# A change to a kernel

A Trainium2 kernel in raw Bass. Each change is traced through the code before it is run; then its result is given, and at the end why.

## The inputs

From the reference program:

~~~python
kernel_name = 'mk_conv_seq_d4_conv_nchw16_r4_045031'
~~~

The reference program's inputs, by name, type and shape:

~~~text
x: float32 [16, 16, 32, 32]
L0_conv_pn_g: float32 [1024]
L0_conv_pn_b: float32 [1024]
L0_conv_Wqk_p: float32 [1024, 2048]
L0_conv_Wv_p: float32 [1024, 1024]
L0_conv_conv_p_w: float32 [128, 1, 3, 3]
L0_conv_conv_p_b: float32 [128]
L0_conv_Wout_p: float32 [1024, 1024]
L0_conv_pln_g: float32 [1024]
L0_conv_pln_b: float32 [1024]
L0_conv_Wqk_w: float32 [1024, 2048]
L0_conv_wn_g: float32 [16384]
L0_conv_wn_b: float32 [16384]
L0_conv_Wv_w: float32 [16384, 1024]
L0_conv_conv_w_w: float32 [128, 1, 3, 3]
L0_conv_conv_w_b: float32 [128]
L0_conv_Wout_w: float32 [1024, 16384]
L1_conv_w1: float32 [16, 16, 3, 3]
L1_conv_b1: float32 [16]
L1_conv_w2: float32 [16, 16, 3, 3]
L1_conv_b2: float32 [16]
L2_conv_w1: float32 [16, 16, 3, 3]
L2_conv_b1: float32 [16]
L2_conv_w2: float32 [16, 16, 3, 3]
L2_conv_b2: float32 [16]
L3_conv_alpha_param: float32 []
L3_conv_beta_param: float32 []
~~~

## The kernel

This version passes the check below. Parts that the changes do not touch are left out, as marked.

~~~python
from contextlib import ExitStack
import concourse.bass as bass
from concourse import mybir
F32 = mybir.dt.float32
ALU = mybir.AluOpType
ACT = mybir.ActivationFunctionType
AX = mybir.AxisListType
P = 128
B, C, S = 16, 16, 32
HEADS = 8
PS = 8
PPW = S // PS
TOK = B * PPW * PPW
PD = PS * PS * C
WD = S * S * C
DH = PD // HEADS
KC = PD // P
TT = TOK // P
NBLK = TT * HEADS
BL = B // TT
G = 4
RG = S // G
WP = S + 2
ROWF = WP * B
ROW = S * B
NSLOT = 4
SLOTF = KC * 1024
HALFF = SLOTF // 2
PREFIX = ["q", "V0", "V1", "V2", "V3", "V4", "k", "V5", "V6", "V7", "v", "wq", "V8", "V9", "wk", "V10", "o",
          "V11", "V12", "V13", "V14", "V15"]
NV = WD // P // KC
NO = WD // 1024
STEPS = 10
NCH = 4
CC = C // NCH
EARLY = 24
SLOTS = STEPS * NCH
LOOP_FROM = NCH + 3
LOOPS = (SLOTS + 1 - LOOP_FROM) // NCH
LOOP_END = LOOP_FROM + NCH * LOOPS
LN_EPS, D_EPS, DT = 1e-5, 1e-6, 0.01
LN2 = 0.6931471805599453
NCONV = 4
WS = 2
EDGES = (0, 6, 12, 18, 24, 28, 32)
SLOTS_OF = tuple(e // WS for e in EDGES[1:])
WAVES = len(SLOTS_OF)
NPIECE = 4
QUAD = 32
# ... lines 50 to 58 left out
def halo_rows(eng, copy, shifts, w, layer, source, waits, halo_sem):
    a_, b_ = columns(w, layer)
    src, halo = source
# ... lines 62 to 65 left out
    for dw in shifts:
        copy(halo[dw * QUAD:(dw + 1) * QUAD, 1:G, at], cols(slice(P - QUAD, P), 0, G - 1, dw)).then_inc(halo_sem, 1)
    for n, dw in enumerate(shifts):
        eng.wait_ge(halo_sem, (w * NCONV + layer) * 2 * len(shifts) + n + 1)
        copy(halo[dw * QUAD:dw * QUAD + C, 0:G - 1, at], cols(slice(0, C), 1, G, dw)).then_inc(halo_sem, 1)
def parts(x):
    return [(2, S)] if x < NCH - 1 else [(2, S // 2 + 1), (S // 2 + 1, S)]
def early_columns(half):
    return (EARLY, S) if half else (0, EARLY)
def conv_done(w, layer):
# ... lines 76 to 82 stand in the diff
    _at += _w
NPARAM = _at
UX = ((1, "SV"), (-1, "-SV"))
UY = ((0, "2DV"), (1, "DV"), (-1, "DV"))
UXY = ((2, "DS"), (1, "2DS"), (-1, "-2DS"), (-2, "-DS"))
UYY = ((0, "6DD"), (1, "4DD"), (-1, "4DD"), (2, "DD"), (-2, "DD"))
UXX = ((0, "-2SS"), (2, "SS"), (-2, "SS"))
# ... lines 90 to 100 stand in the diff
        def sem(name):
            return ctx.enter_context(nc.semaphore(name))
        ring = sb("ring", NSLOT * SLOTF)
        prm = sb("prm", NPARAM)
        ones = sb("ones", P)
        xw = sb("xw", P * B + B)
        xa = sb("xa", G * ROWF)
        reg_a = sb("reg_a", 2048)
# ... lines 109 to 113 left out
        reg_g = sb("reg_g", 2048)
        small = sb("small", 896)
        bank = ctx.enter_context(nc.psum_tensor("bank", [P, 8, 512], F32))
        def par(name):
            a, b = COL[name]
            return prm[:, a:b]
        ident = par("ident")
        slot = [ring[:, r * SLOTF:(r + 1) * SLOTF].rearrange("p (k n) -> p k n", k=KC) for r in range(NSLOT)]
        half = [ring[:, r * HALFF:(r + 1) * HALFF].rearrange("p (k n) -> p k n", k=KC) for r in range(2 * NSLOT)]
# ... lines 123 to 134 left out
        xa4 = xa[:, :].rearrange("p (g w b) -> p g w b", g=G, b=B)
# ... lines 136 to 146 left out
        logit, lmax, wexp, wwt, omd, fct, line, ds, nds = (sm(2) for _ in range(9))
        eps_ln = sm(1)
        dst = sm(TOK // 4)
        dt_ab, five_ab, ten_ab = (sm(2) for _ in range(3))
        neg_b, mid = (sm(1) for _ in range(2))
# ... lines 152 to 176 stand in the diff
        def halo_waits(w, layer):
            if layer == 0:
# ... lines 179 to 182 left out
        def arena(cols):
            la[0] += cols
            return ring[:, la[0] - cols:la[0]]
        u = [reg_a[:, x * ROWF:(x + 1) * ROWF] for x in range(3)] + [reg_g[:, 0:ROWF]]
        u3 = lambda c: u[c].rearrange("p (w b) -> p w b", b=B)
# ... lines 188 to 210 stand in the diff
        k1 = len(PREFIX)
        thin_kinds = [kind for kind in PREFIX if kind[0] in "Vw"]
        U_W = 2 * (max(thin_kinds.index("wq"), thin_kinds.index("wk")) + 1)
        U_V = 2 * len(thin_kinds)
        U_ALL = U_V + 2 * NO
        def released(k, h):
            kind = PREFIX[k] if k < k1 else None
# ... lines 218 to 221 left out
            return pe["slot_used"], 2 * (thin_kinds.index(kind) if kind else len(thin_kinds) + k - k1) + h + 1
        @block.sync
# ... lines 224 to 242 stand in the diff
                        src = contiguous(wv_w[int(kind[1:])], h)
                    sp.dma_start(half[2 * (k % NSLOT) + h], src).then_inc(ld_half[2 * (k % NSLOT) + h], 16)
            for s_ in range(NO - 1):
                r = (k1 + s_) % NSLOT
                for h in range(2):
                    sp.wait_ge(*released(k1 + s_ - NSLOT, h))
                    sp.dma_start(half[2 * r + h], contiguous(wout_w[s_], h)).then_inc(ld_half[2 * r + h], 16)
            r = (k1 + NO - 1) % NSLOT
            for n in range(NPIECE):
                if n % 2 == 0:
                    sp.wait_ge(*released(k1 + NO - 1 - NSLOT, n // 2))
# ... lines 254 to 287 stand in the diff
                    at_ = slice(0 if a_ == 2 else (a_ - 1) * B, ROW if b_ == S else (b_ - 1) * B)
                    sp.dma_start(out[x * P:(x + 1) * P, at_], x3[:, x, at_]).then_inc(st_out, 16)
            sp.wait_ge(st_out, 16 * (NCH + 1))
        @block.tensor
        def _(te):
# ... lines 293 to 295 left out
            def project_t(k, first, between={}):
                for h in range(HEADS):
# ... lines 298 to 304 left out
                    for c in range(KC):
                        if first == 0 and h == 0:
                            te.wait_ge(ac["fl"], c + 1)
                        ins = te.matmul(bank[:, 4 + n % 2, (h % 2) * TOK:(h % 2 + 1) * TOK],
# ... lines 309 to 312 left out
            def thin(k, lhs, b_, n0, start, stop, pieces=False, inside=None):
                for c in range(KC):
# ... lines 315 to 320 left out
                    for j in range(4):
                        ins = te.matmul(bank[32 * j:32 * j + 32, b_, n0:n0 + 256], lhs(c),
# ... lines 323 to 409 left out
            for n in range(4):
# ... lines 411 to 415 left out
                for c in range(HEADS):
                    ins = te.matmul(bank[:, 4 + n % 2, :], pf_t[:, t * HEADS + c, :],
# ... lines 418 to 424 left out
            def conv(w, layer):
                a_, b_ = columns(w, layer)
                src, halo = halo_source(layer)
# ... lines 428 to 443 left out
                te.wait_ge(ve["halo"], 4 * (w * NCONV + layer + 1))
                te.matmul(out_(0, G - 1), hmats[0:6 * C, layer, :], halo[0:6 * C, 0:G - 1, a_ * B:b_ * B],
                          start=False, stop=True, skip_group_check=True)
                te.matmul(out_(G - 1, G), hmats[0:6 * C, layer + NCONV, :], halo[0:6 * C, G - 1, a_ * B:b_ * B],
                          start=False, stop=True, skip_group_check=True).then_inc(pe["conv"], 1)
            for s_ in range(NO):
# ... lines 450 to 512 stand in the diff
                              start=True, stop=True).then_inc(pe["edge"], 1)
        @block.vector
        def _(v):
            n_order = [0]
            def then(ins):
                n_order[0] += 1
                ins.then_inc(ve["order"], 1)
                v.wait_ge(ve["order"], n_order[0])
# ... lines 521 to 528 left out
            for w2 in range(2):
                ins = v.tensor_reduce(reg_g[:, w2 * 256:(w2 + 1) * 256],
# ... lines 531 to 650 left out
            v.wait_ge(po["zero"], 1)
            for t in range(TT):
                tr = reg_b[:, 1024 * (1 - t):1024 * (2 - t)].rearrange("p (w n) -> p w n", n=32)
                then(v.transpose(tr, rows[:, t, :].rearrange("p (r w c) -> p w r c", r=2, w=S)))
# ... lines 655 to 660 stand in the diff
                then(v.tensor_scalar(w0[:, h * P:(h + 1) * P], wv_s[:, h * P:(h + 1) * P], nds[:, h:h + 1], None, ALU.mult))
            then(v.transpose(t1, wv_s))
            then(v.transpose(t2, w0))
            r3 = lambda a: a.rearrange("p (k b) -> p k b", b=2 * B)
            cb = lambda n: par(n).unsqueeze(2).to_broadcast([P, KC, 2 * B])
            then(v.tensor_tensor(r3(t1), r3(t1), cb("cw_w"), ALU.mult))
# ... lines 667 to 672 stand in the diff
                xv = xa4[:, :, 1 + a_:1 + b_, :]
                v.scalar_tensor_tensor(
                    xv, bank[:, layer % 2, 0:G * (b_ - a_) * B].rearrange("p (g w b) -> p g w b", g=G, b=B),
                    par("conv_b")[:, layer:layer + 1], xv, ALU.add, ALU.add).then_inc(ve["conv"], 1)
# ... lines 677 to 682 left out
            v.tensor_tensor(mid, five_ab[:, 0:1], five_ab[:, 1:2], ALU.add).then_inc(ve["scales"], 1)
            def halo_and_conv(w, layer):
                halo_rows(v, v.tensor_copy, (1, 2), w, layer, halo_source(layer), halo_waits(w, layer), ve["halo"])
                if layer % 2:
                    conv(w, layer)
            for s_ in range(NO):
# ... lines 689 to 692 left out
                v.wait_ge(pe["slot_used"], U_V + 2 * (s_ + 1))
                tr = reg_b[:, 1024 + 256 * m:1024 + 256 * (m + 1)]
                v.transpose(tr, bank[:, 4 + m, 0:256]).then_inc(ve["bank_turn"], 1)
                v.wait_ge(ve["bank_turn"], s_ + NSLOT + 1)
                xv = xa4[:, :, 1 + WS * s_:1 + WS * (s_ + 1), :]
                got = tr.rearrange("p (g w b) -> p g w b", g=G, b=2 * B)[:, :, :, 0:B]
# ... lines 699 to 749 stand in the diff
                x3c = x3[:, x, :].rearrange("p (w b) -> p w b", b=B)
                for n, (a_, b_) in enumerate(parts(x)):
                    v.wait_ge(pe["edge"], x + n + 1)
                    got = bank[:, EDGE_BANK[x] + n, 0:(b_ - a_) * B].rearrange("p (w b) -> p w b", b=B)
                    inner = x3c[:, a_ - 1:b_ - 1, :]
                    v.scalar_tensor_tensor(inner, got, 0.7, inner, ALU.mult, ALU.add).then_inc(ve["fin"], 1)
                    w0, w1 = (0 if a_ == 2 else S - 1), (S if b_ == S else 1)
                    step, from_ = max(w1 - w0 - 1, 1), (b_ - a_ - 1 if a_ > 2 else 0)
# ... lines 758 to 769 left out
        def _(a):
# ... lines 771 to 826 left out
            for w, layer in CONV_ORDER:
# ... lines 828 to 832 left out
                a.wait_ge(pe["conv"], w * NCONV + layer + 1)
                a.activation(xb4[:, :, 1 + a_:1 + b_, :],
                             bank[:, layer % 2, 0:G * (b_ - a_) * B].rearrange("p (g w b) -> p g w b", g=G, b=B),
                             ACT.Relu, bias=par("conv_b")[:, layer:layer + 1]).then_inc(ac["conv"], 1)
            def slot_step(k, q, new, old):
# ... lines 838 to 874 stand in the diff
                slot_step(k, k % 2, True, k > 1)
            with a.Fori(1, LOOPS + 1) as i:
# ... lines 877 to 881 left out
        def _(p):
            p.memset(xa[:, :], 0.0).then_inc(po["zero"], 1)
            p.wait_ge(pe["scores"], 4)
            p.memset(reg_d[:, :], 0.0).then_inc(po["zero"], 1)
# ... lines 886 to 941 stand in the diff
    dv = np.eye(S, k=1) - np.eye(S, k=-1)
    edge = np.eye(S)
    edge[0], edge[S - 1] = edge[1], edge[S - 2]
    ops = {"SV": sv / 8, "DV": dv / 8, "SS": sv @ sv / 64, "DS": dv @ sv / 64, "DD": dv @ dv / 64}
# ... lines 946 to 952 stand in the diff
    import concourse.bacc as bacc
    from concourse.bass_utils import run_bass_kernel_spmd
# ... lines 955 to 957 left out
    x8 = x.reshape(TT, BL, C, PPW, PS, PPW, PS)
    d["x_patch"] = x8.transpose(4, 6, 2, 0, 5, 3, 1).reshape(P, KC * TOK)
# ... lines 960 to 966 stand in the diff
    d["wout_w"] = by_slot.transpose(6, 0, 2, 1, 4, 3, 7, 5, 8).reshape(NO, P, SLOTF)
# ... lines 968 to 975 stand in the diff
    cols = {
        "pn_g": L0["pn_g"].reshape(P, KC), "pn_b": L0["pn_b"].reshape(P, KC),
# ... lines 978 to 982 left out
        "conv_b": np.tile(conv_b.T, (RG, 1)),
        "alpha": np.broadcast_to(a["L3_conv_alpha_param"].reshape(1, 1), (P, 1)),
# ... lines 985 to 1002 stand in the diff
    y = r.results[0]["out"].reshape(C, S, S, B)
    return np.ascontiguousarray(y.transpose(3, 0, 1, 2))
~~~

## The check

Each version is built for the chip and then run in the instruction-level simulator with its race detector on. The run must end, and the outputs must be finite and agree with the reference within bounds. A version can fail by a data race, a semaphore race, a deadlock, NaN or inf, wrong values, a read of memory that it has not written, or a refusal by the build. The simulator fills memory that was never written with NaN and refuses most reads of bytes that still belong to an earlier tile.

## Change 1, to the kernel above

~~~diff
--- before.py
+++ after.py
@@ -76,7 +76,7 @@
     return w * NCONV // 2 + layer // 2 + 1
 PARAMS = [("pn_g", KC), ("pn_b", KC), ("pln_g", KC), ("pln_b", KC), ("wn_g", P), ("wn_b", P),
           ("cp_w", 9), ("cp_b", 1), ("cw_w", KC), ("cw_b", KC), ("conv_b", NCONV), ("alpha", 1), ("beta", 1),
-          ("ident", P), ("mask", P), ("pool", P)]
+          ("ident", P), ("mask", P), ("pool", P), ("even", 1), ("odd", 1)]
 COL, _at = {}, 0
 for _n, _w in PARAMS:
     COL[_n] = (_at, _at + _w)
@@ -90,11 +90,13 @@
 MATS = ["SV", "-SV", "DV", "2DV", "SS", "-2SS", "DS", "2DS", "-2DS", "-DS", "DD", "4DD", "6DD"]
 NF = (S - 2) * B
 EDGE_BANK = (3, 4, 0, 1)
-NVM = 2 * len(MATS) * S
+MIXED, OUTER, STEP = 2, 3, 7
+ONE, MINUS_TWO, ALPHA, BETA = range(2 * len(MATS), 2 * len(MATS) + 4)
+NVM = (BETA + 1) * S
 TURNS = NCH - 1
-U_PIECES = 1 + 2 * TURNS
+SEL = 2 * S - RG
 def build(nc, x_patch, x_window, x_conv, params, wqk_p, wv_p, wout_p, wqk_w, wv_w, wout_w,
-          conv_band, conv_halo, vmats, edge, image, out):
+          conv_band, conv_halo, vmats, edge, select, image, out):
     with ExitStack() as ctx:
         def sb(name, cols):
             return ctx.enter_context(nc.sbuf_tensor(name, [P, cols], F32))
@@ -152,25 +154,29 @@
         wft = sm(KC * 2 * B)
         ld_patch, ld_prm, ld_win, ld_img = sem("ld_patch"), sem("ld_prm"), sem("ld_win"), sem("ld_img")
         ld_half = [sem(f"ld_half{r}") for r in range(2 * NSLOT)]
-        ld_band, ld_vm, ld_edge = sem("ld_band"), sem("ld_vm"), sem("ld_edge")
+        ld_band, ld_vm, ld_edge, ld_sel = sem("ld_band"), sem("ld_vm"), sem("ld_edge"), sem("ld_sel")
         pe = {n: sem("pe_" + n) for n in (
             "slot_used", "patch_mean", "patch_var", "win_mean", "pool", "win_var", "pl_mean", "pl_var", "qkv",
-            "scores", "vt", "pt", "attn", "out", "ds", "conv", "fld1", "fld2", "fldxy", "edge")}
+            "scores", "vt", "pt", "attn", "out", "ds", "conv", "fld1", "fld2", "fldxy", "step", "hn", "edge", "chunk")}
         ve = {n: sem("ve_" + n) for n in (
             "order", "consts", "patch_centred", "fl", "pool_sums", "win_sums", "win_centred", "win_sq_sums", "xw", "pl_sums",
             "pl_sq_sums", "pln", "negmax", "prob", "pf", "dsl", "stage", "conv", "bank_turn", "img",
-            "clip1", "clipxy", "clip2", "slope", "outer", "cross", "kh", "diff", "clipd", "u", "scales", "fin", "halo")}
+            "clip1", "clipxy", "clip2", "slope", "outer", "khk", "khh", "clipd", "u", "scales", "mats", "fin", "halo", "u_in", "band")}
         ac = {n: sem("ac_" + n) for n in (
             "order", "patch_sq", "patch_std", "fl", "win_sq", "win_std", "pl_std", "qkv", "vt", "exp", "pt", "rows",
-            "wwk", "wv", "conv", "p2", "sqr", "sqxy", "lnw", "psq", "w15", "lnd", "inv", "end_k", "up_h", "ends", "x3", "halo")}
-        po = {n: sem("po_" + n) for n in ("zero", "bandz", "padz", "cxy", "m", "num", "absum", "hn", "pad")}
-        st_image = [sem(f"st_image{h}") for h in range(2)]
-        ld_u, ld_turn = [sem(f"ld_u{c}") for c in range(NCH)], [sem(f"ld_turn{c}") for c in range(NCH)]
+            "wwk", "wv", "conv", "p2", "sqr", "sqxy", "lnw", "psq", "w15", "lnk", "lnh", "invk", "invh", "low_h", "clip_h", "x3",
+            "halo", "u_in")}
+        po = {n: sem("po_" + n) for n in ("zero", "bandz", "padz", "cxy", "m", "num", "cross", "clip_k", "pad")}
+        st_image, ld_u = sem("st_image"), [sem(f"ld_u{c}") for c in range(NCH)]
+        ld_turn = [[sem(f"ld_turn{t}_{c}") for c in range(NCH)] for t in range(1, NCH)]
         ld_last, st_out = [sem(f"ld_last{n}") for n in range(NPIECE)], sem("st_out")
         block = ctx.enter_context(nc.Block())
         CB = (RG + 2) * C
         bands = reg_c[:, 0:3 * NCONV * CB].rearrange("p (m n) -> p m n", n=CB)
         hmats = xw[:, 0:2 * NCONV * P].rearrange("p (m n) -> p m n", n=P)
+        NB, NH = 3 * NCONV * 3 * C, NCONV * C
+        band_in, halo_in = reg_g[:, 0:NB], reg_g[0:6 * C, NB:NB + NH].rearrange("p (m n) -> p m n", n=C)
+        band_of = [reg_g[:, 640 + n * NB:640 + (n + 1) * NB] for n in range(2)]
         halo_of = {0: reg_e[:, :].rearrange("p (g n) -> p g n", g=G), 1: reg_f[:, :].rearrange("p (g n) -> p g n", g=G)}
         def halo_source(layer):
             return (xa4, halo_of[0]) if layer % 2 == 0 else (xb4, halo_of[1])
@@ -188,23 +194,20 @@
         x3 = arena(NCH * ROW).rearrange("p (x n) -> p x n", x=NCH)
         edge_m = arena(P)
         dual = lambda cols: [arena(cols) for _ in range(2)]
-        vm = arena(NVM)
+        vm, sel = arena(NVM), arena(C * SEL)
         turned = arena(TURNS * NCH * ROWF).rearrange("p (t c n) -> p t c n", t=TURNS, c=NCH)
         u_in = lambda c: u[c][:, B:(S + 1) * B]
-        fld = dual(5 * NF)
-        p2, cxy, mxy, slope = dual(NF), dual(NF), dual(NF), dual(NF)
-        ab, abs_ = dual(2 * NF), dual(NF)
-        num = dual(2 * NF)
-        lnw, den = dual(NF), dual(2 * NF)
-        kh = dual(2 * NF)
-        end_k, up_h, sqm = dual(NF), dual(NF), dual(NF)
+        u_half = lambda c, half: u[c][:, B + early_columns(half)[0] * B:B + early_columns(half)[1] * B]
+        f01, f34, mix = dual(2 * NF), dual(2 * NF), dual(NF)
+        p2, cxy, cross, mxy, sqm, num, slope, lnw = (dual(NF) for _ in range(8))
+        ab, den, inv_h, kh = dual(2 * NF), dual(2 * NF), dual(NF), dual(2 * NF)
+        clip_k, low_h, clip_h = dual(NF), dual(NF), dual(NF)
         assert la[0] <= NSLOT * SLOTF
         def bank_set(q):
             return 5 - 5 * q
-        def fields_in(q, n, m=1):
-            return bank[:, bank_set(q) + n:bank_set(q) + n + m, 0:NF]
-        def mat(name, first, quad):
-            n = MATS.index(name) + (0 if first else len(MATS))
+        def pair(q):
+            return bank[:, bank_set(q):bank_set(q) + 2, 0:NF]
+        def mat(n, quad):
             return vm[quad * QUAD:(quad + 1) * QUAD, n * S:(n + 1) * S]
         def half_ready(eng, k, h):
             eng.wait_ge(ld_half[2 * (k % NSLOT) + h], 16 * (k // NSLOT + 1))
@@ -224,19 +227,17 @@
         def _(sp):
             sp.dma_start(reg_a[:, :], x_patch).then_inc(ld_patch, 16)
             sp.dma_start(xw[:, 0:P * B], x_window).then_inc(ld_win, 16)
-            columns_of = lambda w, h: w[:, :, h * PD // 2:(h + 1) * PD // 2]
             contiguous = lambda w, h: w[:, h * HALFF:(h + 1) * HALFF].rearrange("p (k n) -> p k n", k=KC)
             for k, kind in enumerate(PREFIX):
                 for h in range(2):
                     if k >= NSLOT:
                         sp.wait_ge(*released(k - NSLOT, h))
                     if kind in ("q", "k"):
-                        n0 = 0 if kind == "q" else PD
-                        src = columns_of(wqk_p.rearrange("(p k) n -> p k n", k=KC)[:, :, n0:n0 + PD], h)
+                        src = contiguous(wqk_p[("q", "k").index(kind)], h)
                     elif kind == "v":
-                        src = columns_of(wv_p.rearrange("(p k) n -> p k n", k=KC), h)
+                        src = contiguous(wv_p, h)
                     elif kind == "o":
-                        src = columns_of(wout_p.rearrange("(h d) n -> d h n", d=DH), h)
+                        src = contiguous(wout_p, h)
                     elif kind in ("wq", "wk"):
                         src = contiguous(wqk_w[("wq", "wk").index(kind)], h)
                     else:
@@ -254,34 +255,30 @@
                 sp.dma_start(ring[:, r * SLOTF + n * SLOTF // NPIECE:r * SLOTF + (n + 1) * SLOTF // NPIECE],
                              wout_w[NO - 1, :, n * SLOTF // NPIECE:(n + 1) * SLOTF // NPIECE]).then_inc(ld_last[n], 16)
             sp.wait_ge(pe["slot_used"], U_ALL)
-            sp.dma_start(vm, vmats).then_inc(ld_vm, 16)
+            sp.dma_start(vm[:, 0:ALPHA * S], vmats).then_inc(ld_vm, 16)
+            sp.dma_start(sel, select).then_inc(ld_sel, 16)
             sp.dma_start(edge_m, edge).then_inc(ld_edge, 16)
-            def pieces(t):
-                cut_ = QUAD * t
-                return [(cut_, P, 0)] + ([(0, cut_, P - cut_)] if t else [])
-            def move_image(half):
-                w0, w1 = early_columns(half)
-                to = image[half].rearrange("(c g r) n -> c g r n", c=C, g=G)
-                for r in range(RG):
-                    sp.dma_start(to[:, :, r, :], xa4[r * C:(r + 1) * C, :, 1 + w0:1 + w1, :]).then_inc(st_image[half], 16)
-                sp.wait_ge(st_image[half], 16 * RG)
-                for x in range(NCH):
-                    for t in range(NCH):
-                        whole = u[x] if t == 0 else turned[:, t - 1, x, :]
-                        for p0, p1, from_ in pieces(t):
-                            sp.dma_start(whole[p0:p1, (1 + w0) * B:(1 + w1) * B],
-                                         image[half][x * P + from_:x * P + from_ + p1 - p0, :]).then_inc(ld_u[x], 16)
-            sp.wait_ge(po["padz"], 3)
+            sp.wait_ge(po["padz"], 2)
             sp.wait_ge(ve["conv"], conv_done(WAVES - 2, NCONV - 1))
-            move_image(0)
-            sp.wait_ge(ve["conv"], conv_done(WAVES - 1, NCONV - 1))
-            move_image(1)
+            to = image.rearrange("(c g r) n -> c g r n", c=C, g=G)
+            for r in range(RG):
+                sp.dma_start(to[:, :, r, :], xa4[r * C:(r + 1) * C, :, 1:1 + EARLY, :]).then_inc(st_image, 16)
+            sp.wait_ge(st_image, 16 * RG)
+            for x in range(NCH):
+                sp.dma_start(u_half(x, 0), image[x * P:(x + 1) * P, :]).then_inc(ld_u[x], 16)
+            def turn(c):
+                for t in range(1, NCH):
+                    cut_ = QUAD * t
+                    sp.dma_start(turned[cut_:P, t - 1, c, :], u[c][0:P - cut_, :]).then_inc(ld_turn[t - 1][c], 16)
+                    sp.dma_start(turned[0:cut_, t - 1, c, :], u[c][P - cut_:P, :]).then_inc(ld_turn[t - 1][c], 16)
+            for c in range(NCH):
+                sp.wait_ge(ld_u[c], 16)
+                sp.wait_ge((ve if c % 2 else ac)["u_in"], c // 2 + 1)
+                turn(c)
             with sp.Fori(1, STEPS) as i:
                 for c in range(NCH):
                     sp.wait_ge(po["pad"], i * NCH + (c + 1 - NCH))
-                    for t in range(1, NCH):
-                        for p0, p1, from_ in pieces(t):
-                            sp.dma_start(turned[p0:p1, t - 1, c, :], u[c][from_:from_ + p1 - p0, :]).then_inc(ld_turn[c], 16)
+                    turn(c)
             for x in range(NCH):
                 for n, (a_, b_) in enumerate(parts(x)):
                     sp.wait_ge(ve["fin"], 2 * (x + n + 1))
@@ -450,63 +447,108 @@
                 i, m = s_ // NSLOT, s_ % NSLOT
                 te.wait_ge(ve["bank_turn"], s_ + 1)
                 if s_ == SLOTS_OF[0]:
-                    te.wait_ge(ld_band, 16 * (RG + 9))
+                    te.wait_ge(ve["band"], 2 * G + 3)
                 if s_ in CONV_AHEAD:
                     conv(*CONV_AHEAD[s_])
                 thin(k1 + s_, lambda c: wft[:, c * 2 * B:(c + 1) * 2 * B], 4 + m, 0, True, True, s_ == NO - 1, CONV_INSIDE.get(s_))
                 for w, layer in CONV_AFTER.get(s_, ()):
                     conv(w, layer)
             te.wait_ge(ve["bank_turn"], NO + NSLOT)
+            te.wait_ge(ld_sel, 16)
             te.wait_ge(ve["conv"], conv_done(WAVES - 1, NCONV - 1))
-            def product(dst, c, t, first, terms, n):
+            for x in range(NCH):
+                for g in range(G):
+                    for j in range(CC):
+                        from_ = (x * CC + j) * SEL + (G - 1 - g) * RG
+                        ins = te.matmul(bank[QUAD * j:QUAD * (j + 1), 4 + x, 0:(S - EARLY) * B], sel[:, from_:from_ + S],
+                                        xa4[:, g, 1 + EARLY:1 + S, :], start=(g == 0), stop=(g == G - 1), skip_group_check=True)
+                ins.then_inc(pe["chunk"], 1)
+            def stencil(field, c, t, first, terms, n):
                 off, m = terms[n]
-                image_ = (u[c] if t == 0 else turned[:, t - 1, c, :]).rearrange("p (w b) -> p w b", b=B)
+                m = MATS.index(m) + (0 if first else len(MATS))
+                whole = (u[c] if t == 0 else turned[:, t - 1, c, :]).rearrange("p (w b) -> p w b", b=B)
                 for j in range(NCH):
-                    i_ = (j + t) % NCH
-                    at_ = slice(QUAD * i_, QUAD * (i_ + 1))
-                    last = te.matmul(dst[QUAD * j:QUAD * (j + 1), 0:NF], mat(m, first, i_), image_[at_, 2 + off:S + off, :],
+                    at_ = slice(QUAD * ((j + t) % NCH), QUAD * ((j + t) % NCH + 1))
+                    last = te.matmul(bank[QUAD * j:QUAD * (j + 1), field, 0:NF], mat(m, (j + t) % NCH), whole[at_, 2 + off:S + off, :],
                                      start=(n == 0), stop=(n == len(terms) - 1), skip_group_check=True)
                 return last
-            def fields(k, c, first, i):
-                b1 = bank_set((c + 1) % 2)
-                reuse = not first or c >= 2
-                ux, uy, uxy, uyy, uxx = (bank[:, n, :] for n in (b1, b1 + 1, b1 + 2, 3, 4))
-                if reuse:
-                    te.wait_ge(ve["kh"], k - 2)
-                if not first or c:
-                    te.wait_ge(ve["clip2"], k - 1)
-                if not first:
-                    te.wait_ge(ld_turn[c], i * 16 * 2 * TURNS)
-                te.wait_ge(ld_u[c], 2 * 16 * U_PIECES)
-                for n in range(2):
-                    product(ux, c, 0, first, UX, n)
-                    product(uy, c, 1, first, UY, n)
-                    product(uyy, c, 2, first, UYY, n)
-                product(uxx, c, 0, first, UXX, 0)
-                product(uy, c, 1, first, UY, 2).then_inc(pe["fld1"], 1)
-                product(uyy, c, 2, first, UYY, 2)
-                if reuse:
-                    te.wait_ge(ve["u"], k - 2)
-                for n in range(2):
-                    product(uxx, c, 0, first, UXX, n + 1)
-                    ins = product(uyy, c, 2, first, UYY, n + 3)
-                    if n == 1:
-                        ins.then_inc(pe["fld2"], 1)
-                    product(uxy, c, 3, first, UXY, n)
-                product(uxy, c, 3, first, UXY, 2)
-                product(uxy, c, 3, first, UXY, 3).then_inc(pe["fldxy"], 1)
+            def add(to, m, from_, start, stop):
+                for j in range(NCH):
+                    at_ = slice(QUAD * j, QUAD * (j + 1))
+                    last = te.matmul(bank[at_, to, 0:NF], mat(m, j), from_[at_, :], start=start, stop=stop, skip_group_check=True)
+                return last
+            def slot_step(k):
+                q, n = k % 2, 1 - k % 2
+                i, c = (k - 1) // NCH, (k - 1) % NCH
+                first, new, old, older = i == 0, k <= SLOTS, 1 < k <= SLOTS + 1, k > 2
+                ux, uy, h_sum = bank_set(q), bank_set(q) + 1, bank_set(n) + 1
+                uxy, uyy, uxx = MIXED, OUTER, OUTER + 1
+                if new:
+                    if first:
+                        te.wait_ge(ld_u[c], 16)
+                        te.wait_ge(ac["u_in"], min(c // 2 + 1 + (c == 1), 2))
+                        te.wait_ge(ve["u_in"], min((c + 1) // 2 + (c == 2), 2))
+                    else:
+                        te.wait_ge(po["pad"], k - NCH)
+                    if older:
+                        te.wait_ge(ve["khk"], k - 2)
+                        te.wait_ge(ve["khh"], k - 2)
+                    stencil(ux, c, 0, first, UX, 0)
+                    te.wait_ge(ld_turn[0][c], 32 * (i + 1))
+                    stencil(uy, c, 1, first, UY, 0)
+                    stencil(ux, c, 0, first, UX, 1)
+                    stencil(uy, c, 1, first, UY, 1)
+                    te.wait_ge(ld_turn[1][c], 32 * (i + 1))
+                    if old:
+                        te.wait_ge(ve["clipxy"], k - 1)
+                    stencil(uxy, c, 2, first, UXY, 0)
+                if older:
+                    te.wait_ge(po["clip_k"], k - 2)
+                    if k > 3:
+                        te.wait_ge(ve["u"], k - 3)
+                    add(STEP, ALPHA, clip_k[q], True, False)
+                if new:
+                    stencil(uy, c, 1, first, UY, 2).then_inc(pe["fld1"], 1)
+                    stencil(uxy, c, 2, first, UXY, 1)
+                    te.wait_ge(ld_turn[2][c], 32 * (i + 1))
+                    if old:
+                        te.wait_ge(ve["clip2"], k - 1)
+                    stencil(uyy, c, 3, first, UYY, 0)
+                if older:
+                    te.wait_ge(ac["clip_h"], k - 2)
+                    add(STEP, BETA, clip_h[q], False, True).then_inc(pe["step"], 1)
+                if new:
+                    stencil(uxx, c, 1, first, UXX, 0)
+                    stencil(uxy, c, 2, first, UXY, 2)
+                    stencil(uyy, c, 3, first, UYY, 1)
+                if old:
+                    te.wait_ge(ve["outer"], k - 1)
+                    add(h_sum, ONE, ab[n][:, 0:NF], True, False)
+                if new:
+                    stencil(uxx, c, 1, first, UXX, 1)
+                    stencil(uxy, c, 2, first, UXY, 3).then_inc(pe["fldxy"], 1)
+                    stencil(uyy, c, 3, first, UYY, 2)
+                if old:
+                    add(h_sum, ONE, ab[n][:, NF:2 * NF], False, False)
+                if new:
+                    stencil(uxx, c, 1, first, UXX, 2)
+                    stencil(uyy, c, 3, first, UYY, 3)
+                if old:
+                    te.wait_ge(po["cross"], k - 1)
+                    add(h_sum, MINUS_TWO, cross[n], False, True).then_inc(pe["hn"], 1)
+                if new:
+                    stencil(uyy, c, 3, first, UYY, 4).then_inc(pe["fld2"], 1)
             te.wait_ge(ld_vm, 16)
-            for c in range(NCH):
-                fields(c + 1, c, True, None)
-            for i in range(1, STEPS):
-                for c in range(NCH):
-                    fields(i * NCH + (c + 1), c, False, i)
+            te.wait_ge(ve["mats"], 2)
+            for k in range(1, SLOTS + 3):
+                slot_step(k)
             te.wait_ge(ld_edge, 16)
             for x in range(NCH):
                 if x < 2:
                     te.wait_ge(ve["clip2"], SLOTS)
                 else:
-                    te.wait_ge(ve["kh"], SLOTS - 1)
+                    te.wait_ge(ve["khk"], SLOTS - 1)
+                    te.wait_ge(ve["khh"], SLOTS - 1)
                 te.wait_ge(ve["u"], SLOTS - NCH + x + 1)
                 for n, (a_, b_) in enumerate(parts(x)):
                     te.matmul(bank[:, EDGE_BANK[x] + n, 0:(b_ - a_) * B], edge_m, u[x][:, a_ * B:b_ * B],
@@ -655,6 +697,20 @@
                 then(v.tensor_tensor(tr, tr, kb(dst[:, t * 32:(t + 1) * 32], S), ALU.mult))
                 xv = xa4[:, :, 1:S + 1, t * BL:(t + 1) * BL].rearrange("p g w b -> p w g b")
                 v.tensor_tensor(xv, xv, tr.rearrange("p w (g b) -> p w g b", b=BL), ALU.add).then_inc(ve["img"], 1)
+            v.wait_ge(ld_band, 32)
+            v.wait_ge(po["bandz"], 1)
+            for n, which in enumerate(("even", "odd")):
+                then(v.tensor_scalar(band_of[n], band_in, par(which), None, ALU.mult))
+            for n in range(2):
+                taps = band_of[n].rearrange("p (m n) -> p m n", n=3 * C)
+                for j in range(G):
+                    q0, r = j * QUAD, 2 * j + n
+                    o = bands[q0:q0 + QUAD, :, r * C:(r + 3) * C]
+                    if n:
+                        v.wait_ge(ve["band"], j + 1)
+                        v.tensor_tensor(o, o, taps[q0:q0 + QUAD], ALU.add).then_inc(ve["band"], 1)
+                    else:
+                        v.tensor_copy(o, taps[q0:q0 + QUAD]).then_inc(ve["band"], 1)
             v.wait_ge(ac["wv"], 1)
             wv_s, w0, t1, t2 = (reg_b[:, 256 * n:256 * n + 256] for n in range(4))
             for h in range(2):
@@ -667,6 +723,10 @@
             then(v.tensor_tensor(r3(t1), r3(t1), cb("cw_b"), ALU.add))
             v.wait_ge(ve["img"], TT)
             v.tensor_tensor(wft, t1, t2, ALU.add).then_inc(ve["bank_turn"], NSLOT)
+            v.wait_ge(po["bandz"], 2)
+            for o, which in ((hmats[0:6 * C, 0:NCONV, P - C:P], "even"), (hmats[0:6 * C, 0:NCONV, 0:C], "odd"),
+                             (hmats[0:6 * C, NCONV:, 0:C], "odd")):
+                v.tensor_scalar(o, halo_in, par(which)[0:6 * C], None, ALU.mult).then_inc(ve["band"], 1)
             def conv(w, layer):
                 a_, b_ = columns(w, layer)
                 v.wait_ge(pe["conv"], w * NCONV + layer + 1)
@@ -699,51 +759,48 @@
                 v.tensor_tensor(xv, xv, got, ALU.add).then_inc(ve["stage"], 1)
                 for w, layer in CONV_AFTER.get(s_, ()):
                     halo_and_conv(w, layer)
-            def f(par_, n, m=1):
-                return fld[par_][:, n * NF:(n + m) * NF]
             def slot_step(k, q, c, new, old, older, first=False, done=()):
                 n = 1 - q
-                mixed = lambda s_: fields_in(s_, 2)[:, 0, :]
                 two = lambda a_: a_.rearrange("p (x n) -> p x n", x=2)
+                step = bank[:, STEP, 0:NF]
+                if new:
+                    v.wait_ge(pe["fld1"], k)
+                    v.tensor_scalar(two(f01[q]), pair(q), 10.0, -10.0, ALU.min, ALU.max).then_inc(ve["clip1"], 1)
                 if older:
-                    v.wait_ge(ve["diff"], k - 2)
-                    v.tensor_scalar(mixed(q), mixed(q), mid, DT, ALU.subtract, ALU.min).then_inc(ve["clipd"], 1)
-                if older:
+                    v.wait_ge(pe["step"], k - 2)
+                    v.tensor_scalar(step, step, five_ab[:, 1:2], DT, ALU.subtract, ALU.min).then_inc(ve["clipd"], 1)
                     v.wait_ge(ve["clipd"], k - 2)
                     if first and k - 2 <= NCH:
                         v.wait_ge(ac["x3"], k - 2)
                     inner = u[c][:, 2 * B:S * B]
-                    v.scalar_tensor_tensor(inner, mixed(q), -DT, inner, ALU.max, ALU.add).then_inc(ve["u"], 1)
-                if new:
-                    v.wait_ge(pe["fld1"], k)
-                    v.tensor_scalar(two(f(q, 0, 2)), fields_in(q, 0, 2), 10.0, -10.0, ALU.min, ALU.max).then_inc(ve["clip1"], 1)
+                    v.scalar_tensor_tensor(inner, step, -DT, inner, ALU.max, ALU.add).then_inc(ve["u"], 1)
                 if old:
                     v.wait_ge(po["num"], k - 1)
-                    v.wait_ge(po["hn"], k - 1)
-                    v.wait_ge(ac["inv"], k - 1)
-                    v.tensor_tensor(two(kh[n]), two(num[n]), fields_in(n, 0, 2), ALU.mult).then_inc(ve["kh"], 1)
+                    v.wait_ge(ac["invk"], k - 1)
+                    v.tensor_tensor(kh[n][:, 0:NF], num[n], pair(n)[:, 0, :], ALU.mult).then_inc(ve["khk"], 1)
                 for x in done:
                     finish(x)
                 if new:
+                    v.wait_ge(pe["fldxy"], k)
+                    v.tensor_scalar(mix[q], bank[:, MIXED, 0:NF], 10.0, -10.0, ALU.min, ALU.max).then_inc(ve["clipxy"], 1)
+                if old:
+                    v.wait_ge(pe["hn"], k - 1)
+                    v.wait_ge(ac["invh"], k - 1)
+                    v.tensor_tensor(kh[n][:, NF:2 * NF], pair(n)[:, 1, :], inv_h[n], ALU.mult).then_inc(ve["khh"], 1)
+                if new:
                     v.wait_ge(pe["fld2"], k)
-                    v.tensor_scalar(two(f(q, 3, 2)), bank[:, 3:5, 0:NF], 10.0, -10.0, ALU.min, ALU.max).then_inc(ve["clip2"], 1)
-                    v.wait_ge(pe["fldxy"], k)
-                    v.tensor_scalar(mixed(q), mixed(q), 10.0, -10.0, ALU.min, ALU.max).then_inc(ve["clipxy"], 1)
+                    v.tensor_scalar(two(f34[q]), bank[:, OUTER:OUTER + 2, 0:NF], 10.0, -10.0, ALU.min, ALU.max).then_inc(ve["clip2"], 1)
+                    v.wait_ge(ac["p2"], k)
                     v.wait_ge(ac["sqr"], k)
-                    v.scalar_tensor_tensor(slope[q], fields_in(q, 1)[:, 0, :], 1.0, p2[q],
-                                           ALU.add, ALU.add).then_inc(ve["slope"], 1)
+                    v.scalar_tensor_tensor(slope[q], pair(q)[:, 1, :], 1.0, p2[q], ALU.add, ALU.add).then_inc(ve["slope"], 1)
                     v.wait_ge(ve["clip2"], k)
-                    v.scalar_tensor_tensor(two(ab[q]), fields_in(q, 0, 2), 1.0, two(f(q, 3, 2)),
-                                           ALU.add, ALU.mult).then_inc(ve["outer"], 1)
-                if old:
-                    v.wait_ge(ac["ends"], k - 1)
-                    v.scalar_tensor_tensor(mixed(n), end_k[n], ten_ab[:, 0:1], mixed(n),
-                                           ALU.min, ALU.add).then_inc(ve["diff"], 1)
-                if new:
-                    v.wait_ge(po["cxy"], k)
-                    v.wait_ge(ve["clipxy"], k)
-                    v.wait_ge(ac["sqxy"], k)
-                    v.scalar_tensor_tensor(cxy[q], cxy[q], -2.0, mixed(q), ALU.mult, ALU.mult).then_inc(ve["cross"], 1)
+                    v.scalar_tensor_tensor(two(ab[q]), pair(q), 1.0, two(f34[q]), ALU.add, ALU.mult).then_inc(ve["outer"], 1)
+            v.wait_ge(ld_vm, 16)
+            for n, m in enumerate((ALPHA, BETA)):
+                v.tensor_scalar(vm[:, m * S:(m + 1) * S], vm[:, ONE * S:(ONE + 1) * S], dt_ab[:, n:n + 1], None, ALU.mult).then_inc(ve["mats"], 1)
+            for x in range(1, NCH, 2):
+                v.wait_ge(pe["chunk"], x + 1)
+                v.tensor_copy(u_half(x, 1), bank[:, 4 + x, 0:(S - EARLY) * B]).then_inc(ve["u_in"], 1)
             v.wait_ge(ve["scales"], 1)
             def finish(x):
                 v.wait_ge(ac["x3"], x + 1)
@@ -838,37 +895,36 @@
                 n = 1 - q
                 if new:
                     a.wait_ge(ve["clip1"], k)
-                    a.activation(p2[q], fld[q][:, 0:NF], ACT.Square).then_inc(ac["p2"], 1)
-                    a.activation(fields_in(q, 0, 2), fld[q][:, 0:2 * NF].rearrange("p (x n) -> p x n", x=2),
-                                 ACT.Square).then_inc(ac["sqr"], 1)
+                    a.activation(p2[q], f01[q][:, 0:NF], ACT.Square).then_inc(ac["p2"], 1)
+                    a.activation(pair(q), f01[q].rearrange("p (x n) -> p x n", x=2), ACT.Square).then_inc(ac["sqr"], 1)
+                    a.wait_ge(ve["clipxy"], k)
+                    a.activation(sqm[q], mix[q], ACT.Square).then_inc(ac["sqxy"], 1)
                 if old:
-                    a.wait_ge(ve["kh"], k - 1)
-                    a.activation(up_h[n], kh[n][:, NF:2 * NF], ACT.Relu, bias=5.0, scale=-1.0).then_inc(ac["up_h"], 1)
-                    a.activation(end_k[n], kh[n][:, 0:NF], ACT.Relu, bias=five_ab[:, 0:1],
-                                 scale=dt_ab[:, 0:1]).then_inc(ac["end_k"], 1)
-                    a.wait_ge(ac["up_h"], k - 1)
-                    a.wait_ge(ac["end_k"], k - 1)
-                    a.activation(fields_in(n, 2)[:, 0, :], up_h[n], ACT.Relu, bias=ten_ab[:, 1:2],
-                                 scale=neg_b).then_inc(ac["ends"], 1)
+                    a.wait_ge(ve["khh"], k - 1)
+                    a.activation(low_h[n], kh[n][:, NF:2 * NF], ACT.Relu, bias=5.0, scale=-1.0).then_inc(ac["low_h"], 1)
+                    a.wait_ge(ac["low_h"], k - 1)
+                    a.activation(clip_h[n], low_h[n], ACT.Relu, bias=10.0, scale=-1.0).then_inc(ac["clip_h"], 1)
                 if new:
-                    a.wait_ge(ve["clipxy"], k)
-                    a.activation(sqm[q], fields_in(q, 2)[:, 0, :], ACT.Square).then_inc(ac["sqxy"], 1)
                     a.wait_ge(ve["slope"], k)
                     a.activation(lnw[q], slope[q], ACT.Ln, bias=D_EPS).then_inc(ac["lnw"], 1)
                     a.activation(den[q][:, 0:NF], slope[q], ACT.Square).then_inc(ac["psq"], 1)
                     a.wait_ge(ac["lnw"], k)
                     a.activation(den[q][:, NF:2 * NF], lnw[q], ACT.Exp, bias=LN2, scale=1.5).then_inc(ac["w15"], 1)
                     a.wait_ge(ac["psq"], k)
+                    a.activation(den[q][:, 0:NF], den[q][:, 0:NF], ACT.Ln, bias=D_EPS).then_inc(ac["lnk"], 1)
                     a.wait_ge(ac["w15"], k)
-                    a.activation(den[q], den[q], ACT.Ln, bias=D_EPS).then_inc(ac["lnd"], 1)
-                if not new:
-                    return
-                a.wait_ge(ve["outer"], k)
-                a.wait_ge(ac["lnd"], k)
-                a.activation(fields_in(q, 0, 2), den[q].rearrange("p (x n) -> p x n", x=2), ACT.Exp,
-                             scale=-1.0).then_inc(ac["inv"], 1)
+                    a.activation(den[q][:, NF:2 * NF], den[q][:, NF:2 * NF], ACT.Ln, bias=D_EPS).then_inc(ac["lnh"], 1)
+                    a.wait_ge(ve["outer"], k)
+                    a.wait_ge(ac["lnk"], k)
+                    a.activation(pair(q)[:, 0, :], den[q][:, 0:NF], ACT.Exp, scale=-1.0).then_inc(ac["invk"], 1)
+                    a.wait_ge(ac["lnh"], k)
+                    a.activation(inv_h[q], den[q][:, NF:2 * NF], ACT.Exp, scale=-1.0).then_inc(ac["invh"], 1)
+            for x in range(0, NCH, 2):
+                a.wait_ge(pe["chunk"], x + 1)
+                a.activation(u_half(x, 1), bank[:, 4 + x, 0:(S - EARLY) * B], ACT.Copy).then_inc(ac["u_in"], 1)
             for x in range(NCH):
-                a.wait_ge(ld_u[x], 2 * 16 * U_PIECES)
+                a.wait_ge(ld_u[x], 16)
+                a.wait_ge((ve if x % 2 else ac)["u_in"], x // 2 + 1)
                 a.activation(x3[:, x, :], u_in(x), ACT.Copy, scale=0.3).then_inc(ac["x3"], 1)
             a.wait_ge(ve["scales"], 1)
             for k in range(1, LOOP_FROM):
@@ -886,56 +942,38 @@
             p.wait_ge(ve["img"], TT)
             p.memset(bands, 0.0).then_inc(po["bandz"], 1)
             p.wait_ge(po["bandz"], 1)
-            for r in range(RG):
-                p.dma_start(bands[r * C:(r + 1) * C, :, r * C:(r + 3) * C],
-                            conv_band.rearrange("c (m n) -> c m n", n=3 * C)).then_inc(ld_band, 16)
+            p.dma_start(band_in, conv_band).then_inc(ld_band, 16)
+            p.dma_start(reg_g[0:6 * C, NB:NB + NH], conv_halo).then_inc(ld_band, 16)
             p.wait_ge(pe["slot_used"], U_V)
             p.memset(hmats, 0.0).then_inc(po["bandz"], 1)
-            p.wait_ge(po["bandz"], 2)
-            halo_src = conv_halo.rearrange("c (s m n) -> c s m n", s=2, n=C)
-            for dw in range(3):
-                q0, shift = dw * QUAD, slice(dw * C, (dw + 1) * C)
-                p.dma_start(hmats[q0 + C:q0 + 2 * C, 0:NCONV, 0:C], halo_src[shift, 0]).then_inc(ld_band, 16)
-                p.dma_start(hmats[q0 + C:q0 + 2 * C, NCONV:, 0:C], halo_src[shift, 0]).then_inc(ld_band, 16)
-                p.dma_start(hmats[q0:q0 + C, 0:NCONV, P - C:P], halo_src[shift, 1]).then_inc(ld_band, 16)
             p.memset(reg_e[:, :], 0.0).then_inc(po["zero"], 1)
             p.wait_ge(ve["pf"], 4)
             p.memset(reg_f[:, :], 0.0).then_inc(po["zero"], 1)
             p.memset(reg_a[:, :], 0.0).then_inc(po["padz"], 1)
+            p.wait_ge(ve["band"], 2 * G + 3)
             p.memset(reg_g[:, :], 0.0).then_inc(po["padz"], 1)
-            p.wait_ge(pe["slot_used"], U_ALL)
-            p.memset(turned.rearrange("p t c (w b) -> p (t c) w b", b=B)[:, :, 0:S + 2:S + 1, :], 0.0).then_inc(po["padz"], 1)
-            p.wait_ge(ac["halo"], 2 * WAVES * NCONV)
-            p.wait_ge(ve["halo"], 4 * WAVES * NCONV)
-            def slot_step(k, q, new, old, border=None):
-                n = 1 - q
-                if old:
-                    p.wait_ge(po["absum"], k - 1)
-                    p.wait_ge(ve["cross"], k - 1)
-                    p.tensor_tensor(num[n][:, NF:2 * NF], abs_[n], cxy[n], ALU.add).then_inc(po["hn"], 1)
-                if new:
+            for k in range(1, SLOTS + 3):
+                q, n = k % 2, 1 - k % 2
+                if k <= SLOTS:
                     p.wait_ge(ve["clip1"], k)
-                    p.tensor_tensor(cxy[q], fld[q][:, 0:NF], fld[q][:, NF:2 * NF], ALU.mult).then_inc(po["cxy"], 1)
-                if new:
+                    p.tensor_tensor(cxy[q], f01[q][:, 0:NF], f01[q][:, NF:2 * NF], ALU.mult).then_inc(po["cxy"], 1)
+                if 1 < k <= SLOTS + 1:
+                    p.wait_ge(ve["khk"], k - 1)
+                    p.tensor_scalar(clip_k[n], kh[n][:, 0:NF], 5.0, -5.0, ALU.min, ALU.max).then_inc(po["clip_k"], 1)
+                if 2 < k <= SLOTS - 2:
+                    p.wait_ge(ve["u"], k - 2)
+                    image_ = u3((k - 3) % NCH)
+                    p.tensor_tensor(image_[:, 1:S + 1:S - 1, :], image_[:, 2:S:S - 3, :],
+                                    ones[:, 0:2 * B].rearrange("p (x b) -> p x b", x=2), ALU.mult).then_inc(po["pad"], 1)
+                if k <= SLOTS:
                     p.wait_ge(ve["clip2"], k)
-                    p.tensor_tensor(mxy[q], fld[q][:, 3 * NF:4 * NF], fld[q][:, 4 * NF:5 * NF], ALU.mult).then_inc(po["m"], 1)
-                if border is not None:
-                    p.wait_ge(ve["u"], k - 2)
-                    inner = u3(border)[:, 2:S:S - 3, :]
-                    p.tensor_tensor(u3(border)[:, 1:S + 1:S - 1, :], inner, ones[:, 0:2 * B].rearrange("p (x b) -> p x b", x=2), ALU.mult).then_inc(po["pad"], 1)
-                if new:
+                    p.tensor_tensor(mxy[q], f34[q][:, 0:NF], f34[q][:, NF:2 * NF], ALU.mult).then_inc(po["m"], 1)
+                    p.wait_ge(ve["clipxy"], k)
+                    p.wait_ge(po["cxy"], k)
+                    p.tensor_tensor(cross[q], cxy[q], mix[q], ALU.mult).then_inc(po["cross"], 1)
+                    p.wait_ge(ac["sqxy"], k)
                     p.wait_ge(po["m"], k)
-                    p.wait_ge(ac["sqxy"], k)
-                    p.tensor_tensor(num[q][:, 0:NF], mxy[q], sqm[q], ALU.subtract).then_inc(po["num"], 1)
-                    p.wait_ge(ve["outer"], k)
-                    p.tensor_tensor(abs_[q], ab[q][:, 0:NF], ab[q][:, NF:2 * NF], ALU.add).then_inc(po["absum"], 1)
-            for k in range(1, LOOP_FROM):
-                slot_step(k, k % 2, True, k > 1, (k - 3) % NCH if k > 2 else None)
-            with p.Fori(1, LOOPS + 1) as i:
-                for m in range(NCH):
-                    slot_step(i * NCH + (m + 3), (m + 3) % 2, True, True, m % NCH)
-            for k in range(LOOP_END, SLOTS + 2):
-                slot_step(k, k % 2, k <= SLOTS, True, (k - 3) % NCH if k + 2 <= SLOTS else None)
+                    p.tensor_tensor(num[q], mxy[q], sqm[q], ALU.subtract).then_inc(po["num"], 1)
     return nc
 def vertical_operators(np):
     sv = np.eye(S) * 2 + np.eye(S, k=1) + np.eye(S, k=-1)
@@ -946,7 +984,7 @@
     def op(name):
         factor = name[:-2]
         return {"": 1, "-": -1}.get(factor) or int(factor), ops[name[-2:]]
-    mats = [(op(n)[0] * op(n)[1]).T for n in MATS] + [(op(n)[0] * op(n)[1] @ edge).T for n in MATS]
+    mats = [(op(n)[0] * op(n)[1]).T for n in MATS] + [(op(n)[0] * op(n)[1] @ edge).T for n in MATS] + [np.eye(S), -2 * np.eye(S)]
     return (np.tile(np.concatenate(mats, 1), (NCH, 1)).astype(np.float32), np.kron(np.eye(CC), edge.T).astype(np.float32))
 def kernel(**inputs):
     import numpy as np
@@ -960,7 +998,9 @@
     d["x_window"] = x.transpose(2, 3, 1, 0).reshape(P, P * B)
     d["x_conv"] = x.reshape(B, C, G, RG, S).transpose(3, 1, 2, 4, 0).reshape(P, G * ROW)
     L0 = {k[len("L0_conv_"):]: v for k, v in a.items() if k.startswith("L0_conv_")}
-    d["wqk_p"], d["wv_p"], d["wout_p"] = L0["Wqk_p"], L0["Wv_p"], L0["Wout_p"]
+    d["wqk_p"] = L0["Wqk_p"].reshape(P, KC, 2, 2, PD // 2).transpose(2, 0, 3, 1, 4).reshape(2, P, SLOTF)
+    d["wv_p"] = L0["Wv_p"].reshape(P, KC, 2, PD // 2).transpose(0, 2, 1, 3).reshape(P, SLOTF)
+    d["wout_p"] = L0["Wout_p"].reshape(HEADS, DH, 2, PD // 2).transpose(1, 2, 0, 3).reshape(P, SLOTF)
     d["wqk_w"] = L0["Wqk_w"].reshape(32, 4, KC, 2, PD).transpose(3, 1, 0, 2, 4).reshape(2, P, SLOTF)
     d["wv_w"] = L0["Wv_w"].reshape(P, NV, SLOTF).transpose(1, 0, 2)
     by_slot = L0["Wout_w"].reshape(4, KC, 32, G, 4, 2, NO, WS, C)
@@ -968,8 +1008,8 @@
     by_quadrant = lambda t: np.broadcast_to(t.reshape(1, 4, 32).transpose(0, 2, 1)[:, :, None, :], (4, 32, 2, 4)).reshape(P, KC)
     conv_w = np.stack([a[f"L{l}_conv_w{i}"] for l in (1, 2) for i in (1, 2)])
     conv_b = np.stack([a[f"L{l}_conv_b{i}"] for l in (1, 2) for i in (1, 2)])
-    d["conv_band"] = conv_w[:, :, :, ::-1, :].transpose(2, 0, 4, 3, 1).reshape(C, 3 * NCONV * 3 * C)
-    d["conv_halo"] = conv_w[:, :, :, 0::2, :].transpose(4, 2, 3, 0, 1).reshape(3 * C, 2 * NCONV * C)
+    d["conv_band"] = np.tile(conv_w[:, :, :, ::-1, :].transpose(2, 0, 4, 3, 1).reshape(C, 3 * NCONV * 3 * C), (RG, 1))
+    d["conv_halo"] = conv_w[:, :, :, 2::-2, :].transpose(4, 3, 2, 0, 1).reshape(6 * C, NCONV * C)
     tok = np.arange(P)
     rows = tok // 4
     pooled_at = np.arange(P) % 32
@@ -985,18 +1025,21 @@
         "beta": np.broadcast_to(a["L3_conv_beta_param"].reshape(1, 1), (P, 1)),
         "ident": np.eye(P, dtype=np.float32),
         "mask": np.where(tok[:, None] % BL == tok[None] % BL, 0.0, -1e30).astype(np.float32),
+        "even": (tok // C % 2 == 0).astype(np.float32)[:, None], "odd": (tok // C % 2).astype(np.float32)[:, None],
         "pool": (((rows // 4)[:, None] * 4 + (tok % 4)[:, None]) == pooled_at[None]).astype(np.float32) / 16,
     }
     d["params"] = np.concatenate([cols[n] for n, _ in PARAMS], 1)
     d["vmats"], d["edge"] = vertical_operators(np)
+    row_of = (np.arange(SEL)[None] - (S - RG) == np.arange(RG)[:, None]).astype(np.float32)
+    d["select"] = np.einsum("rs,ck->rcks", row_of, np.eye(C, dtype=np.float32)).reshape(P, C * SEL)
     nc = bacc.Bacc("TRN2", target_bir_lowering=False, num_devices=1)
     arrays, args = {}, []
     for n in ("x_patch", "x_window", "x_conv", "params", "wqk_p", "wv_p", "wout_p", "wqk_w", "wv_w", "wout_w",
-              "conv_band", "conv_halo", "vmats", "edge"):
+              "conv_band", "conv_halo", "vmats", "edge", "select"):
         arrays[n] = np.ascontiguousarray(d[n])
         assert arrays[n].dtype == np.float32, n
         args.append(nc.dram_tensor(n, arrays[n].shape, F32, kind="ExternalInput").ap())
-    args.append([nc.dram_tensor(f"image{h}", (C * S, n * B), F32).ap() for h, n in enumerate((EARLY, S - EARLY))])
+    args.append(nc.dram_tensor("image", (C * S, EARLY * B), F32).ap())
     args.append(nc.dram_tensor("out", (NCH * P, ROW), F32, kind="ExternalOutput").ap())
     build(nc, *args)
     r = run_bass_kernel_spmd(nc, [arrays], core_ids=[0])
~~~

### Trace

1. Hunks, in order.
- PARAMS gains the columns `even` and `odd`.
- Constants: `NVM = 30 * 32 = 960`, `SEL = 56`, PSUM banks MIXED 2, OUTER 3 and 4, STEP 7. `build` gains `select`.
- Semaphores: `ld_sel`, `step`, `hn`, `chunk`, `band`, `u_in`, `mats` and others, with `ld_turn` split per turn. `band_in`, `halo_in` and `band_of` live in `reg_g`.
- The ring arena is laid out again. `sel`, `mix`, `cross` and `inv_h` are new, and `end_k` and the PSUM helper are gone.
- SP: contiguous weights, one early image DMA per chunk, then `turn(c)`.
- PE: a selection matmul into banks 4 to 7, stencils, identity adds, and a `slot_step` up to slot 42.
- DVE: band and halo construction, scaled identities, `u_half` copies, and a new slot body.
- ACT: new slot body and `u_half` copies for chunks 0 and 2.
- Pool: band DMAs into `reg_g`, fewer `padz` increments, and an unrolled loop.
- Host: new layouts for weights, bands, halo, masks and `select`.

2. Arena space. x3 2048, edge 128, vm 960, sel 896 and turned 6528 make 10560. The pairs f01, f34 and mix take 4800. Eight NF pairs take 7680. ab, den, inv_h and kh take 6720, and the last three pairs 2880. The total is 32640 of 32768 columns, if `la` starts at 0 (its line is left out). The printed assert holds.

3. Bands. NB = 576 and NH = 64, so `band_of` ends at 640 + 1152 = 1792 of 2048. Does the odd add cover its copy? Quadrant j takes columns from r = 2j for even rows and from 2j+1 for odd rows. The add waits `ve["band"] >= j + 1`, and DVE, a strict FIFO, makes the four copies first. r = 7 ends at column 160 = CB. The total is 4 + 4 + 3 = 11 = `2 * G + 3`, which PE and Pool both wait for before conv and before the `reg_g` memset. Earlier users of `reg_g` stand partly in left-out lines.

4. Halo. `2::-2` yields kh 2, then 0, so rows are dw*32 + s*16 + in. The even mask (kh 2) fills columns P-C to P, and the odd mask (kh 0) fills 0 to C. These are the old placements. `bandz` 2 is waited for after the Pool memset of hmats.

5. Selection. Output row m takes s = (3-g)*8 + m, nonzero where s - 24 = r, so m = 8g + r. The largest s is 55, below SEL = 56. Partition order (r c) matches xa. Four quadrants of a bank each start at g = 0 and stop at g = 3. The Trainium skill's PSUM page ties the written-bits to bank and quadrant, so the four groups do not disturb each other.

6. Reuse of banks 4 to 7.
- Slot 1 writes bank 4 after `ac["u_in"] >= 1`.
- Slot 2 writes banks 5 and 6 after ve 1 and ac 2.
- Slot 3 writes bank 7 after ve 2.
Every chunk has been read by then.

7. Zeroing of u against the new writers. Pool issues `p.memset(reg_a[:, :], 0.0).then_inc(po["padz"], 1)` and then `p.memset(reg_g[:, :], 0.0).then_inc(po["padz"], 1)`. u[0..2] lie in columns 0 to 1632 of `reg_a` and u[3] in columns 0 to 544 of `reg_g`. `u_half(x, 1)` covers columns 400 to 528 of each. SP waits `po["padz"], 2` before its DMAs into `u_half(x, 0)`, so half 0 is ordered.

Half 1 is written by `a.activation(u_half(x, 1), ...)` and `v.tensor_copy(u_half(x, 1), ...)`, each after `pe["chunk"]`. Does that chain contain `padz`? PE reaches the chunk matmuls through `bank_turn`, `ld_sel` and `ve["conv"]`. The sel DMA is issued before SP's `padz` wait, so `ld_sel` carries nothing from it. DVE also waits `ld_vm`, issued earlier still.

8. Other routes from Pool. PE and Pool wait `ve["band"]`, which DVE raises before Pool's `reg_g` memset, so that edge points the wrong way. The `po["zero"]` increments for reg_e and reg_f precede the `reg_a` memset, so waiting for them proves nothing about it. In the old code both halves were written by SP after `padz`, and ACT read u after `ld_u`; that protection went with `move_image(1)`. The waits in `halo_waits` are left out. No printed line carries `padz` to ACT or DVE. Whole-register memsets therefore overlap the ACT writes of u[0] and u[2] and the DVE writes of u[1] and u[3] with no order.

9. Slots, middle trip k = 10 (q = 0).
- PE waits khk and khh 8, then stencils banks 5 and 6. Bank 2 waits clipxy 9, and banks 3 and 4 wait clip2 9.
- Bank 7 waits `ve["u"] >= 7` before the add for field 8.
- clip_k[1] is rewritten for field 9 after khk 9. DVE issued khk 9 after waiting step 8, and step 8 follows step 7 on PE, so the old field 7 was read.
- cross, mix and ab of field 8 are protected by hn 8, waited for in DVE slot 9.
No collision appears.

10. Turned copies. Each turn adds 32 to `ld_turn[t-1][c]`, and PE waits `32 * (i + 1)`. Pads run for k = 3 to 38, giving 36, and the last PE wait is `pad >= 36` at k = 40. SP's first repeated turn waits pad 1, behind step 1, which PE issues after the stencils of slot 1. This closes.

11. Arithmetic. Old: b * relu(10 - relu(5 - H)) and a clipped K with offset 5a, minus `mid`. New: a * clip(K) + b * (clip(H) + 5), minus `five_ab[:, 1:2]`. These agree, if the left-out definitions match their names. vmats supplies 28 * 32 = 896 columns, and ALPHA and BETA follow.

12. Tail. PE issues edge matmuls only after slot 42, which waits `ac["clip_h"] >= 40` and so khh 40, from DVE slot 41. In DVE `for x in done: finish(x)` stands before khh. A nonempty `done` at k = 41 would wait for `pe["edge"]` while PE waits for khh 40: a hang. The call that sets `done` is left out, so this stays possible and unproved.

13. Correction to step 8's weight. In time the memsets lie far ahead of the chunk copies, since the Wout slots are still to stream after U_V. Numbers would therefore come out right. The fault is the missing order, which matters because the race detector is on.

14. Weighing. The unordered overlap of Pool's memsets with the new ACT and DVE writes of `u_half(x, 1)` rests on printed lines and is met before the time loop. The possible hang at slot 41 comes later and depends on an unseen call. Layouts, space, banks and slot reuse close. The forecast is a data race on u. The doubt is a hidden `padz` wait or a detector that looks only at overlap in time.

Verdict before the run: it fails with a data race (chance of passing: 42 in 100).

### Result

The version failed with a data race.

~~~text
RaceCondition: Single-core race (core 0)
WRITE(reg_a) without proper synchronization with prior op WRITE(reg_a) which is Pool instruction #13, but this WRITE is only synchronized with Pool instructions through #12.
Prior Instruction I-7518 :  PL Memset out=[dt.float32@reg_a_set:[[2048, 128], [1, 2048]]] mode=Const constant=0  update:S[po_padz]++1
Current Instruction I-7192 : ACT Activation wait:S[pe_chunk]>=1 out=[dt.float32@reg_a_set+400:[[2048, 128], [1, 128]]] in=[dt.float32@bank_set+2048:[[4096, 128], [1, 128]], 0, 1, 0] func=ActivationFunctionType.Copy  update:S[ac_u_in]++1
~~~

## Trying a fix

Step 7 found this fault. The prior write, I-7518, is the `po_padz` memset of `reg_a`; the current one, I-7192, writes `u_half(0, 1)` at offset 400 = 25 * 16 after `pe_chunk` alone. ACT and DVE each need `padz` 2 before their copies; the DVE ones cover u[1] and u[3].

~~~diff
--- before.py
+++ after.py
@@ -799,4 +799,5 @@
             for n, m in enumerate((ALPHA, BETA)):
                 v.tensor_scalar(vm[:, m * S:(m + 1) * S], vm[:, ONE * S:(ONE + 1) * S], dt_ab[:, n:n + 1], None, ALU.mult).then_inc(ve["mats"], 1)
+            v.wait_ge(po["padz"], 2)
             for x in range(1, NCH, 2):
                 v.wait_ge(pe["chunk"], x + 1)
@@ -920,4 +921,5 @@
                     a.wait_ge(ac["lnh"], k)
                     a.activation(inv_h[q], den[q][:, NF:2 * NF], ACT.Exp, scale=-1.0).then_inc(ac["invh"], 1)
+            a.wait_ge(po["padz"], 2)
             for x in range(0, NCH, 2):
                 a.wait_ge(pe["chunk"], x + 1)
~~~

`padz` counts exactly two increments, so a wait for 2 puts both whole-register memsets before all four late copies. Pool's own waits, `ve["pf"]` and `ve["band"]` 11, should be met before DVE reaches the new wait, so no cycle is expected. No space or other count changes. The remaining risk is a fault hidden behind this one, chiefly the possible hang at slot 41, which rests on the left-out call that sets `done`. Chance of passing: 85 in 100.

The patched version deadlocked.

~~~text
DeadlockException: Deadlock detected!
simulate(): machine quiescent with 25 timeline(s) still parked — deadlock:
  Core 0: ACT waits for DVE, DVE waits for PE, PE waits for ACT.
  The program has branches, so an instruction said to be still to come may never run.
  Core 0: ACT is stuck at I-7502 (Activation, kernel.py:905): ve_khh (Sem165) is 39 and must be >= 40. DVE I-6944 (TensorTensor, kernel.py:789) would add 1, but comes 9 instructions after I-6932, where DVE is stuck.
  Core 0: DVE is stuck at I-6932 (TensorScalarPtr, kernel.py:813): pe
~~~

### A second try, on top of the first

The race on `reg_a` is no longer reported; a second fault that it hid now shows, the hang that step 12 left possible. ACT, at I-7502, needs `ve_khh` 40 and sees 39. I-6944 would supply it, 9 instructions behind I-6932, where DVE is stuck; the message is cut at `pe`, very likely `pe_edge` in `finish`. The change issues every edge matmul after PE's slot 42, which waits for `ac["clip_h"]` 40, and so for `khh` 40 from DVE's slot 41, yet leaves the `done` loop before `khh`. The left-out call thus likely passes a nonempty `done` at 41. A repair must issue `khh` before `finish`. Moving the loop behind it also leaves slot 42 with its update of u first.

~~~diff
--- before.py
+++ after.py
@@ -779,6 +779,4 @@
                     v.wait_ge(ac["invk"], k - 1)
                     v.tensor_tensor(kh[n][:, 0:NF], num[n], pair(n)[:, 0, :], ALU.mult).then_inc(ve["khk"], 1)
-                for x in done:
-                    finish(x)
                 if new:
                     v.wait_ge(pe["fldxy"], k)
@@ -788,4 +786,6 @@
                     v.wait_ge(ac["invh"], k - 1)
                     v.tensor_tensor(kh[n][:, NF:2 * NF], pair(n)[:, 1, :], inv_h[n], ALU.mult).then_inc(ve["khh"], 1)
+                for x in done:
+                    finish(x)
                 if new:
                     v.wait_ge(pe["fld2"], k)
~~~

In slot 41 DVE then raises `khh` 40 before any edge wait, so ACT can clip H, PE can finish slot 42 and the edge matmuls of chunks 0 to 2 need only `u` 37 to 39, already raised. Chunk 3 needs `u` 40 and must be finished after slot 42's update of u, as before the change. No count or space moves. What remains is a late race or wrong values in the tail, where left-out lines of `finish` and its calls matter. Chance of passing: 84 in 100.

The patched version passed the check.

The run confirms that the two patches together remove the race and the hang; the first did not pass alone, the second was not run alone, and nothing was run on a chip. The waits cure the race, the moved loop the hang, giving up only `finish` ahead of `khh`. "A repair must issue `khh` before `finish`" is false: PE could issue the edge products of chunks 0 to 2 before slot 42. They also wait for `clip2` 40, or `khk` and `khh` 39. Which chunks `done` names was guessed.

## Why change 1 failed

The deciding rule, that overlapping writes by two engines need a semaphore chain, is in the message and in the Trainium skill's architecture page. Before the change SP wrote both halves after `sp.wait_ge(po["padz"], 3)`, and ACT read u only after `ld_u`. The chip lacks the order too, and a late memset would zero image columns. Whether it could run so late is not run; the distance in the code makes it unlikely.

The second fault follows from engines that work through their streams in order: a wait may not stand before the increment on which its own release depends. Before the change the edge products waited for `clip2`, `kh` and `u`, and PE had no slot 42 that waited for the last H result.

The trace in hindsight. The forecast was right. Steps 7 and 8 decided it, and the message confirms the u[0] pair; the races on the other three chunks were not reported by a run. Recounts agree: 32640 of 32768 columns, 11 `band` increments, 36 pads. The hang that step 12 left as possible showed once the race was gone. The patched version does not have it, since `finish(x)` now follows khh; PE's slot 42 still precedes all edge products. The `done` call is left out, so its chunks are not known. Step 13's "Numbers would therefore come out right" is a guess about timing. Step 8's "No printed line carries `padz` to ACT or DVE" holds only up to the copies: ACT's `a.wait_ge(ld_u[x], 16)` carries it, but stands behind them. Steps 3 and 11 rested partly on left-out lines.

To carry over. When a write moves from a DMA queue to a compute engine, list the waits that stood before the old write, here `padz` for the zeroing memset, and check that each one that still guards an overlap reaches the new writing engine, by a wait of its own or through a chain of others. When work is added ahead of a product that another engine waits for, check that this engine issues, before that wait, all that the added work needs from it.
